# Graph message-passing layer with gathered node rows, scatter sums and normalization

A Trainium2 kernel in raw Bass, and a series of changes to it. Each change is traced through the code, then its result is given.

The kernel walks the edges in pairs of 512-edge groups, four pairs to a turn. The PE transposes edge attributes and runs the edge network in `psH`, `psE` and `psM`, ACT copies and applies activations, and DVE's `pre` adds gathered node rows to the messages in `h`. Pool gathers those rows from `table` into the four places of `gathered`, counting landings on `gather_in` and waiting on `pre_ready` before it reuses a place. Each pair is summed into a 64-node window per group by one-hot matmuls into `psS` (the very last group into `psT`), copied by ACT to `found`, and added by DVE into the running `sums` and `counts`. Blocks of 512 nodes whose edges are all done are staged, multiplied, normalized and stored inside the loop, each engine keeping its own `blocks` counter, and the remaining blocks are finished at the end.

## The inputs

The reference program's inputs, by name, type and shape:

~~~text
x: float32 [6250, 128]
src: int32 [106250]
dst: int32 [106250]
edge_attr_64: float32 [106250, 64]
edge_weight: float32 [106250]
L0_gnn_We1: float32 [64, 128]
L0_gnn_be1: float32 [128]
L0_gnn_We2: float32 [128, 128]
L0_gnn_be2: float32 [128]
L0_gnn_Wt: float32 [1, 128]
L0_gnn_bt: float32 [128]
L0_gnn_Wn1: float32 [256, 128]
L0_gnn_bn1: float32 [128]
L0_gnn_Wn2: float32 [128, 128]
L0_gnn_bn2: float32 [128]
~~~

## The kernel

This version passes the check below. Parts that the changes do not touch are left out, as marked.

~~~python
from contextlib import ExitStack
import concourse.bass as bass
from concourse import mybir
ALU = mybir.AluOpType
ACT = mybir.ActivationFunctionType
AX_X = mybir.AxisListType.X
F32 = mybir.dt.float32
BF16 = mybir.dt.bfloat16
I32 = mybir.dt.int32
DVE_ENGINE = mybir.EngineType.DVE
PE_ENGINE = mybir.EngineType.PE
ACT_ENGINE = mybir.EngineType.Activation
P = 128
TILES = 4
GE = TILES * P
SG = 4
SE = SG * GE
W = 64
EPS = 1e-5
NEWTON = 3
NEWTON_START = 0x5f375a86
RSTD_STEPS = 3 + 3 * NEWTON
BT = 4
XCH = 2
RING = 4
PAIR = 2
PE2 = PAIR * GE
EF_LAG, MSG_LAG, H_LAG, SUM_LAG, ADD_LAG, SUPER_LAG = 1, 2, 3, 3, 4, 6
RAW, RAW_BEFORE = 8, 4
ORDER = [0, 2, 1, 3]
SRC_AT = 7
def gnn_kernel(nc, x, src, dst, edge_attr, edge_weight, We1, be1, We2, be2, Wt, bt, Wn1, bn1, Wn2, bn2, out):
    N, C = x.shape
    E, F = edge_attr.shape
    SUPERS = 1 + E // SE
    G = SUPERS * SG
    SHARED = SUPERS * SE - E
    PAIRS = G // PAIR
    BODY = 4
    SLOTS = PAIR * BODY
    TURNS = SUPERS // 2
    SPAN_TABLES = 4
    SUFFIX_STEPS = next(n for n in range(16) if 1 << n >= SUPERS)
    STEPS = PAIRS + SUPER_LAG - 1
    ROWS = [P, G - P]
    BN = BT * P
    FULL = N // BN
    LAST = N - FULL * BN
    BLOCKS = [(P, BT)] * FULL + [(LAST, 1)]
    CHUNKS = FULL // XCH
    JOBS = BLOCKS + [(P, BT)] * RAW_BEFORE
    ZERO = -(-(N + W) // len(BLOCKS))
# ... lines 53 to 55 left out
    table = nc.dram_tensor("node_table", (N, C), F32).ap()
    spans_dram = nc.dram_tensor("spans_dram", (G, 2), I32).ap()
    with ExitStack() as ctx:
        def sb(name, shape, dt=F32):
            return ctx.enter_context(nc.sbuf_tensor(name, shape, dt))
        def psum(name, shape):
            return ctx.enter_context(nc.psum_tensor(name, shape, F32))
        def sem(name):
            return ctx.enter_context(nc.semaphore(name))
# ... lines 65 to 110 left out
        raw_pairs = [h[:, 4:6, :], h[:, 6:8, :], raw_own[:, 0:2, :], raw_own[:, 2:4, :]]
        xT = efw[:, :, :].rearrange("p a (b t n) -> p (a b) t n", b=2, t=BT)
        staged_sums, staged_counts = staged_own[:, 0, :], staged_own[:, 1, :]
        y_rows = staged_own[:, 2, :].rearrange("p (t c) -> p t c", c=C)
        psH = psum("psH", [P, 2, GE])
        psT = psum("psT", [P, PAIR * 2 * P])
        psS = psum("psS", [P, 512])
        psE = psum("psE", [P, 2, GE])
        psM = psum("psM", [P, PAIR, GE])
        pair_sums = psS[:, 0:PAIR * W].rearrange("p (q w) -> p q w", q=PAIR)
        y_ps = psS[:, PAIR * W:PAIR * W + 2 * C]
        last_sums = [psS[:, 0:W], psT[:, 0:W]]
        xT_banks = [psT[:, :], psS[:, :]]
        table_banks = [psE[:, 0, :], psE[:, 1, :], psM[:, 0, :], psM[:, 1, :]]
        end_banks = [psM[:, 0, 0:C], psE[:, 1, 0:C], psH[:, 0, 0:C], psH[:, 1, 0:C]]
        ids_banks = [[psH[:, 0, :], psH[:, 1, :]], [psM[:, 0, :], psM[:, 1, :]]]
        raw_bank = psS[:, :]
        raw_xT = onehot[:, 1, :, :].rearrange("p t w -> p (t w)")
        wn1_in, weights_in, late_in, src_in, dst_in = (
            sem(n) for n in ("wn1_in", "weights_in", "late_in", "src_in", "dst_in"))
        x_in = [sem(f"x_in{i}") for i in range(CHUNKS + 1)]
        table_out = [sem(f"table_out{i}") for i in range(3)]
        span_out, spans_in = sem("span_out"), sem("spans_in")
        ea_in = [sem(f"ea_in{i}") for i in range(2)]
        ew_in = [sem(f"ew_in{i}") for i in range(2)]
        raw_e_in = [sem(f"raw_e_in{i}") for i in range(3)]
        raw_in = [sem(f"raw_in{i}") for i in range(RAW)]
        gather_in = [sem(f"gather_in{i}") for i in range(BODY)]
        last_gather_in = [sem(f"last_gather_in{i}") for i in range(1 + TILES)]
        y_out = sem("y_out")
        ident_ready, zero_ready, window_ids_ready, tables_zero = (
            sem(n) for n in ("ident_ready", "zero_ready", "window_ids_ready", "tables_zero"))
        xT_ps, xT_ready, table_ps, table_ready = (sem(n) for n in ("xT_ps", "xT_ready", "table_ps", "table_ready"))
        raw_xT_ps, raw_xT_ready, raw_ps, raw_ready = (
            sem(n) for n in ("raw_xT_ps", "raw_xT_ready", "raw_ps", "raw_ready"))
        src_cast, dst_cast, dst_moved = sem("src_cast"), sem("dst_cast"), sem("dst_moved")
        dst_shifted = sem("dst_shifted")
# ... lines 148 to 166 left out
        class Room:
            def __init__(self, name, rows, n, at, free, bank, sums, counts, y, x_at):
                self.rows, self.bank, self.sums, self.counts, self.y, self.x_at = rows, bank, sums, counts, y, x_at
                self.at = at
# ... lines 171 to 176 left out
        def tiled(a):
            return a.rearrange("p (t c) -> p t c", c=C)
# ... lines 179 to 184 left out
        def by_block(a):
            return a[0:FULL * BN].rearrange("(b p t) c -> p b (t c)", p=P, t=BT), a[FULL * BN:N]
        x_blocks, x_last = by_block(x)
        out_blocks, out_last = by_block(out)
        table_blocks, table_last = by_block(table)
        def wait(eng, semaphore, value):
            if not (isinstance(value, int) and value <= 0):
                eng.wait_ge(semaphore, value)
        def wait_table(eng):
            for r, n in enumerate((RING, RING, len(BLOCKS) - 2 * RING)):
                eng.wait_ge(table_out[r], 16 * n)
        def live(i, k, lag):
            return not isinstance(i, int) or 0 <= i * BODY + k - lag < PAIRS
        def upto(n):
            return min(n, PAIRS) if isinstance(n, int) else n
        def super_at(i, k):
            return i * 2 + (k - SUPER_LAG) // 2
        def super_live(i, k):
            return k % 2 == 0 and (not isinstance(i, int) or 0 <= super_at(i, k) < SUPERS)
        def super_place(k):
            return (k - SUPER_LAG) * PAIR % SLOTS
        checked = {}
        def straight_line(eng, step, finish):
            for s in range(STEPS):
                if s == BODY:
                    eng.wait_ge(spans_ready, SPAN_TABLES)
                    eng.nop(nofuse=True)
                step(s // BODY, s % BODY)
                finish(s // BODY, s % BODY)
# ... lines 214 to 245 left out
        STAGE, TILE, Y, SCALE, ROWS_AT = 0, 1, 3, 0, 1
        def count_blocks(eng, name):
            blocks = eng.alloc_register(name)
            eng.reg_mov(blocks, 0)
            return blocks
        def lowest_of(engine, i):
            return nc.values_load(lowest[0:1, bass.ds(i * 2 - 2, 1)], engines=(engine,), min_val=0, max_val=N - 1)
        def finish_one(eng, blocks, low, work, last):
            b = eng.snap(blocks, min_val=0, max_val=FULL)
            with eng.If(low - b * BN >= BN):
                work(eng.snap(blocks, min_val=0, max_val=FULL - 1))
                if last:
                    eng.reg_add(blocks, blocks, 1)
        def widest_of(engine, m):
            return nc.values_load(widest[0:1, bass.ds(m, 1)], engines=(engine,), min_val=0, max_val=N - 1)
        def span_of(engine, g):
            return (nc.values_load(spans[0:1, bass.ds(g, 1), 0], engines=(engine,), min_val=0, max_val=N - 1),
                    nc.values_load(spans[0:1, bass.ds(g, 1), 1], engines=(engine,), min_val=0, max_val=N - 1))
        def least_of(engine, g):
            return nc.values_load_multi_w_load_instructions(
                spans[0:1, bass.ds(g, PAIR), 0], engines=(engine,), min_val=0, max_val=N - 1,
                skip_runtime_bounds_check_because="the least of the group's nodes, which the inputs bound")[1]
        def by_group(a):
            return [a[E - SE:E].rearrange("(g e) -> g e", e=GE),
                    a[0:(P - SG) * GE].rearrange("(g e) -> g e", e=GE),
                    a[(P - SG) * GE:(G - SG) * GE].rearrange("(g e) -> g e", e=GE)]
# ... lines 272 to 279 left out
        N_WEIGHTS = len(loads_act) + len(loads_sp)
        @block.sync
        def _(sp):
            def load_x(c):
                sp.dma_start(x_sb[:, c * XCH:(c + 1) * XCH, :],
                             x_blocks[:, c * XCH:(c + 1) * XCH, :]).then_inc(x_in[c], 16)
            def load_rows(tile, a, landed):
                last, first, second = by_group(a)
                for to, of in ((tile[0:SG, 0, :], last), (tile[SG:P, 0, :], first), (tile[0:ROWS[1], 1, :], second)):
                    sp.dma_start(to, of).then_inc(landed, 16)
            def load_edges(slot, start):
                sp.dma_start(ea[slot][:, :, :],
                             edge_attr[bass.ds(start, SE), :].rearrange("(g p j) f -> p g (j f)", p=P, j=TILES))\
                    .then_inc(ea_in[slot], 16)
            def load_weights_of(slot, start):
                sp.dma_start(ew[slot][:, :, :].rearrange("p g e -> p (g e)"),
                             edge_weight[bass.ds(start, SE)].rearrange("(a e) -> a e", a=1).to_broadcast([P, SE]))\
                    .then_inc(ew_in[slot], 16)
            def load_raw_e(n, a, b):
                part = src[E - SE:E] if a < SG else src[0:SE]
                sp.dma_start(raw_e[:, a:b, :], part.rearrange("(g p j) -> p g j", p=P, j=TILES)
                             [:, a % SG:(b - 1) % SG + 1, :]).then_inc(raw_e_in[n], 16)
# ... lines 302 to 311 left out
            for to, of in loads_sp:
                sp.dma_start(to, of).then_inc(weights_in, 16)
            for b, (rows, n) in enumerate(BLOCKS):
                sp.wait_ge(table_ready, b + 1)
# ... lines 316 to 326 left out
            for to, of in loads_late:
                sp.dma_start(to, of).then_inc(late_in, 16)
            load_weights_of(1, 0)
            for m in range(2, SUPERS):
# ... lines 331 to 337 left out
        def _(pool):
            pool.memset(ident[:, :], 0.0).then_inc(ident_ready, 1)
            pool.wait_ge(ident_ready, 1)
            pool.affine_select(out=ident[:, :], in_=ident[:, :], compare_op=ALU.not_equal, fill=1.0,
                               base=0, pattern=[[-1, P]], channel_multiplier=1).then_inc(ident_ready, 1)
            pool.iota(window_ids[:, :], pattern=[[1, W]], base=0, channel_multiplier=0,
                      allow_small_or_imprecise_dtypes=True).then_inc(window_ids_ready, 1)
            pool.memset(zero_c[:, :], 0.0).then_inc(zero_ready, 1)
            def gather_rows(to, rows, index, landed):
                pool.indirect_dma_start(to, None, rows, bass.IndirectOffsetOnAxis(index, 0)).then_inc(landed, 16)
            for g in range(RAW):
                if g % 2 == 0 and g <= SG:
                    pool.wait_ge(raw_e_in[g // 2], 16)
                for t in range(TILES):
                    gather_rows(raw_rows[g][:, t * C:(t + 1) * C], x, raw_e[:, g, ORDER[t]:ORDER[t] + 1], raw_in[g])
            pool.wait_ge(src_e_ready, 2)
            wait_table(pool)
            for p in range(RAW // PAIR, PAIRS):
                if p >= RAW // PAIR + BODY:
                    pool.wait_ge(pre_ready, p - (BODY - 1))
                    pool.nop(nofuse=True)
                if p > RAW // PAIR:
                    pool.wait_ge(gather_in[(p - 1) % BODY], (p - 1) // BODY * (16 * TILES * PAIR))
                    pool.nop(nofuse=True)
                for q in range(PAIR):
                    for t in range(TILES):
                        if p < PAIRS - 1:
                            landed = gather_in[p % BODY]
                        else:
                            landed = last_gather_in[0 if q == 0 else 1 + t]
                        gather_rows(gathered[:, p % BODY * PAIR + q, t * C:(t + 1) * C], table,
                                    src_e[:, p * PAIR + q, t:t + 1], landed)
        @block.scalar
        def _(act):
            for to, of in loads_first:
                act.dma_start(to, of).then_inc(wn1_in, 16)
            for to, of in loads_act:
                act.dma_start(to, of).then_inc(weights_in, 16)
            act.wait_ge(zero_ready, 1)
            nc.scalar.activation(shift[:, 0:1], zero_c[:, :], ACT.Sigmoid).then_inc(full.y_done, 1)
            def zero_counts(b):
                at = slice(b * ZERO, min(N + W, (b + 1) * ZERO))
                nc.scalar.activation(counts[:, at], zero_c[:, :].to_broadcast([P, at.stop - at.start]), ACT.Copy)\
                    .then_inc(tables_zero, 1)
            for b, (rows, n) in enumerate(JOBS):
                act.wait_ge(xT_ps, b + 1)
                wait(act, table_ps, b - (RING - 1))
                nc.scalar.activation(xT[:, b % RING, 0:n, 0:rows],
                                     xT_banks[b % 2].rearrange("p (t n) -> p t n", t=BT)[:, 0:n, 0:rows],
                                     ACT.Copy).then_inc(xT_ready, 1)
                if b < len(BLOCKS):
                    zero_counts(b)
            act.wait_ge(weights_in, 16 * N_WEIGHTS)
            blocks = count_blocks(act, "act_blocks")
            def copy_sums(g, k):
                act.wait_ge(sum_ps, g + 1)
                nc.scalar.activation(found[:, k % BODY, :, 0, :], pair_sums, ACT.Copy).then_inc(sums_ready, 1)
            def copy_last_sums(q):
                act.wait_ge(sum_ps, PAIRS + q)
                nc.scalar.activation(found[:, (PAIRS - 1) % BODY, q, 0, :], last_sums[q], ACT.Copy)\
                    .then_inc(sums_ready, 1)
            def relu(at):
                return nc.scalar.activation(at, at, ACT.Relu)
            def last_step(at):
# ... lines 402 to 410 left out
            def copy_raw(n):
                act.wait_ge(raw_xT_ps, n + 1)
                nc.scalar.activation(raw_xT, raw_bank, ACT.Copy).then_inc(raw_xT_ready, 1)
            def step(i, k):
                s = i * BODY + k
                if s >= PAIRS + 2:
                    if s == PAIRS + 2:
                        last_step((PAIRS - 1) % BODY * PAIR)
                    return
                if live(i, k, ADD_LAG):
                    copy_sums(s - ADD_LAG, k - ADD_LAG)
                if TILE < k <= TILE + BT // 2 and 1 <= i < TURNS:
                    if k == TILE + 1:
                        low["now"] = lowest_of(ACT_ENGINE, i)
                    finish_one(act, blocks, low["now"], lambda b: copy_tiles((k - TILE - 1) * 2), False)
                if live(i, k, H_LAG):
                    g = s - H_LAG
                    at = g % BODY * PAIR
                    act.wait_ge(pre_ready, g + 1)
                    relu(h[:, at:at + PAIR, :].rearrange("p q e -> p (q e)")).then_inc(h_ready, 1)
                if live(i, k, 0):
                    act.wait_ge(eaT_ps, s + 1)
                    nc.scalar.activation(eaT[:, k % 2, :], psT[:, :], ACT.Copy).then_inc(eaT_ready, 1)
                if s < RAW - RAW_BEFORE - 1:
                    copy_raw(s)
                if s == 0:
                    act.wait_ge(table_out[0], 16 * RING)
                    relu_h1(s)
                if s == 1:
                    act.wait_ge(table_out[1], 16 * RING)
                if live(i, k, 0):
                    if s < BODY:
                        for n in ([], [0], [1], [2, 3])[s]:
                            weigh(n)
                    else:
                        weigh(s)
                    if s:
                        relu_h1(s)
                if s == RAW - RAW_BEFORE - 2:
                    copy_raw(s + 1)
            def weigh(s):
                if s % 2 == 0:
                    act.wait_ge(ew_in[s // 2 % 2], s // BODY * 16 + 16)
                wait(act, efw_ready, s - 1)
                nc.scalar.activation(
                    tw[:, s % 2, :].rearrange("c (o i m) -> c o i m", o=2, i=2),
# ... lines 457 to 459 left out
            def relu_h1(s):
                act.wait_ge(h1_ps, s + 1)
                nc.scalar.activation(h1[:, s % 2, :], psH[:, :, :].rearrange("p r e -> p (r e)"), ACT.Relu,
                                     bias=be1_c[:, :]).then_inc(h1_ready, 1)
            def copy_tiles(t):
                nc.scalar.activation(y_rows[:, t:t + 2, :].rearrange("p t c -> p (t c)"), y_ps, ACT.Copy)\
                    .then_inc(y_copied, 1)
            def make_rows(room, b, tiles):
                act.wait_ge(room.shift_ready, b + 1)
                act.nop(nofuse=True)
                for t in tiles:
                    nc.scalar.activation(room.x_at(b, t, 1).rearrange("p a c -> p (a c)"), room.y[:, t, :],
                                         ACT.Identity, bias=shift[:, t:t + 1], scale=rstd[:, t:t + 1])\
                        .then_inc(room.y_done, 1)
            def make_block(b):
                make_rows(full, b, range(BT))
                store_block(b)
            def store_block(b):
                act.wait_ge(full.y_done, b * BT + (BT + full.free))
                act.dma_start(out_blocks[:, bass.ds(b, 1), :], x_sb[:, bass.ds(b, 1), :]).then_inc(y_out, 16)
            def finish(i, k):
                if k == ROWS_AT and 2 <= i <= TURNS:
                    finish_one(act, blocks, low["now"], make_block, True)
            low = {}
            straight_line(act, step, finish)
            b = act.snap(blocks, min_val=0, max_val=FULL)
            with act.If(b < FULL):
                b = act.snap(blocks, min_val=0, max_val=FULL - 1)
                make_rows(full, b, range(BT // 2))
                store_block(b)
                with act.If(b < FULL - 1):
                    with act.Fori(b + 1, FULL) as b:
# ... lines 492 to 494 left out
        def _(pe):
            def transpose_ids(a, b):
                rows = ids_f[0:ROWS[b], a, b, :].rearrange("g (p j) -> g j p", j=TILES)
                for q, j in enumerate(ORDER):
                    mm = nc.tensor.transpose(ids_banks[a][b][:, q * P:q * P + ROWS[b]], rows[:, j, :],
                                             ident[0:ROWS[b], 0:ROWS[b]])
                mm.then_inc((src_ps, dst_ps)[a], 1)
            def transpose_x(b):
                rows, n = JOBS[b]
                if b >= len(BLOCKS):
                    pe.wait_ge(raw_in[b - len(BLOCKS)], 16 * TILES)
                elif b % XCH == 0:
                    pe.wait_ge(x_in[b // XCH], 16)
                wait(pe, xT_ready, b - 1)
                of = x_sb[0:rows, b, :] if b < len(BLOCKS) else raw_rows[b - len(BLOCKS)]
                for q in range(n):
                    mm = nc.tensor.transpose(xT_banks[b % 2][:, q * P:q * P + rows],
                                             of[:, q * C:(q + 1) * C], ident[0:rows, 0:rows])
                mm.then_inc(xT_ps, 1)
            def multiply_x(b):
                rows, n = JOBS[b]
                pe.wait_ge(xT_ready, b + 1)
                wait(pe, table_ready, b - 3)
                for q in range(n):
                    mm = nc.tensor.matmul(table_banks[b % 4][0:rows, q * P:(q + 1) * P], xT[:, b % RING, q, 0:rows],
                                          wn1[:, 0, :], start=True, stop=True)
                mm.then_inc(table_ps, 1)
            pe.wait_ge(ident_ready, 2)
            for b in range(2):
# ... lines 524 to 541 left out
            def more_windows(m, s, k, wide):
                with pe.If(wide >= W):
                    wait(pe, efw_ready, upto(s - EF_LAG))
                    if isinstance(m, int) and m == SUPERS - 1:
                        pe.wait_ge(last_h, 1 + TILES)
                    else:
                        pe.wait_ge(h_ready, s - (SUPER_LAG - 2))
                    for q in range(SG):
                        lo, hi = span_of(PE_ENGINE, m * SG + q)
                        with pe.If(hi - lo >= W):
                            with pe.Fori(lo + W, hi + 1, W):
# ... lines 553 to 555 left out
                                for t in range(TILES):
                                    mm = nc.tensor.matmul(psE[:, 0, 0:W],
                                                          h[:, super_place(k) + q, t * C:(t + 1) * C],
                                                          onehot_more[:, t, :], start=(t == 0), stop=(t == TILES - 1))
                                mm.then_inc(more_sum, 1)
                                pe.wait_ge(more_added, n)
            def multiply_tile(rows, room, at, bank):
                nc.tensor.matmul(bank, room.sums[:, at], wn2[:, :], start=True, stop=False)
                return nc.tensor.matmul(bank, room.counts[:, at], bn2_all[:, :], start=False, stop=True)
            def node_tiles(b, t):
                if t == 0:
                    pe.wait_ge(staged, b * 2 + 2)
                    pe.nop(nofuse=True)
                for q in range(2):
                    mm = multiply_tile(P, full, slice((t + q) * P, (t + q + 1) * P), y_ps[:, q * C:(q + 1) * C])
                if t + 2 == BT:
                    mm.then_inc(full.y_ps, 1)
            def add_up(to, k, q, t):
                return nc.tensor.matmul(to, h[:, (k - SUM_LAG) % BODY * PAIR + q, t * C:(t + 1) * C],
                                        onehot[:, (k - SUM_LAG) % 2, q * TILES + t, :],
                                        start=(t == 0), stop=(t == TILES - 1))
            def step(i, k):
                s = i * BODY + k
                if checked[PE_ENGINE] and super_live(i, k):
                    more_windows(super_at(i, k), s, k, widest_of(PE_ENGINE, super_at(i, k)))
                raw = isinstance(i, int) and i == 0
                if k == TILE and not (isinstance(i, int) and not 1 <= i < TURNS):
                    low["now"] = lowest_of(PE_ENGINE, i)
                if raw and k == 3:
                    raw_product(3)
                    pe.wait_ge(late_in, 32)
                if live(i, k, 0):
                    wait(pe, eaT_ready, s)
                    if k % 2 == 0:
                        pe.wait_ge(ea_in[k // 2], i * 16 + 16)
                    for q in range(PAIR):
                        for a in range(2):
                            mm = nc.tensor.transpose(psT[:, (a * PAIR + q) * P:(a * PAIR + q + 1) * P],
                                                     ea[k // 2][:, k % 2 * PAIR + q, a * P:(a + 1) * P], ident[:, :])
                    mm.then_inc(eaT_ps, 1)
                if raw and k < 3:
                    raw_transposes(k)
# ... lines 598 to 605 left out
                if live(i, k, MSG_LAG):
# ... lines 607 to 612 left out
                    for q in range(PAIR):
                        for t in range(TILES):
                            of = slice((t * PAIR + q) * P, (t * PAIR + q + 1) * P)
                            mm = nc.tensor.matmul(psM[:, q, t * P:(t + 1) * P], efw[:, (k - MSG_LAG) % 2, of],
                                                  wn1[:, 1, :], start=True, stop=True)
                    mm.then_inc(msg_ps, 1)
                if raw and k == SUM_LAG:
                    pe.wait_ge(raw_ready, RAW - RAW_BEFORE)
                if late_sums:
                    sums_step(i, k, s)
                if live(i, k, 0):
                    pe.wait_ge(eaT_ready, s + 1)
                    if raw and k == 0:
                        pe.wait_ge(src_e_ready, 2)
                    for a in range(2):
                        mm = nc.tensor.matmul(psH[:, a, :], we1[a * F:(a + 1) * F, :],
                                              eaT[a * F:(a + 1) * F, k % 2, :], start=True, stop=True)
                    mm.then_inc(h1_ps, 1)
                if raw and k in (0, 2):
                    raw_product(k)
                if live(i, k, EF_LAG):
                    if raw and k == EF_LAG:
                        pe.wait_ge(table_ready, len(JOBS))
                        pe.wait_ge(h1_ready, 1)
                    if isinstance(i, int) and s - EF_LAG == PAIRS - 1:
                        pe.wait_ge(h1_ready, PAIRS)
                    for r in range(2):
                        mm = nc.tensor.matmul(psE[:, r, :], we2[:, :], h1[:, (k - EF_LAG) % 2, r * GE:(r + 1) * GE],
                                              start=True, stop=True)
                    mm.then_inc(ef_ps, 1)
                if raw and k == 1:
                    raw_product(1)
                if raw and k == 2:
                    raw_transposes(3)
            def sums_step(i, k, s):
                if live(i, k, SUM_LAG) and not (isinstance(i, int) and s - SUM_LAG == PAIRS - 1):
                    pe.wait_ge(h_ready, s - SUM_LAG + 1)
                if TILE <= k < TILE + BT // 2 and not (isinstance(i, int) and not 1 <= i < TURNS):
                    finish_one(pe, blocks, low["now"], lambda b: node_tiles(b, (k - TILE) * 2), k > TILE)
                if live(i, k, SUM_LAG):
                    g = s - SUM_LAG
                    if isinstance(i, int) and g == PAIRS - 1:
                        sum_last(k)
                    else:
                        for q in range(PAIR):
                            for t in range(TILES):
                                mm = add_up(pair_sums[:, q, :], k, q, t)
                        mm.then_inc(sum_ps, 1)
            def sum_last(k):
                pe.wait_ge(sums_ready, PAIRS - 1)
                for q in range(PAIR):
                    for t in range(TILES):
                        pe.wait_ge(last_h, 1 if q == 0 else 2 + t)
                        mm = add_up(last_sums[q], k, q, t)
                    mm.then_inc(sum_ps, 1)
                    if q == 0 and not checked[PE_ENGINE]:
                        multiply_counts()
            def multiply_counts():
                pe.wait_ge(last_counted, 2 * PAIR)
                nc.tensor.matmul(last.bank[0:LAST, 0:C], counts[:, FULL * BN:N], bn2_all[:, :], start=True, stop=False)
                b = pe.snap(blocks, min_val=0, max_val=FULL)
                with pe.If(b < FULL):
                    b = pe.snap(blocks, min_val=0, max_val=FULL - 1)
                    pe.wait_ge(staged, b * 2 + 1)
                    pe.nop(nofuse=True)
                    for t in range(BT):
                        nc.tensor.matmul(end_banks[t], staged_counts[:, t * P:(t + 1) * P], bn2_all[:, :],
                                         start=True, stop=False)
            def raw_transposes(n):
                pe.wait_ge(raw_in[RAW_BEFORE + n], 16 * TILES)
                wait(pe, raw_ready, n)
                for q in range(TILES):
                    mm = nc.tensor.transpose(raw_bank[:, q * P:(q + 1) * P],
                                             raw_rows[RAW_BEFORE + n][:, q * C:(q + 1) * C], ident[:, :])
                mm.then_inc(raw_xT_ps, 1)
            def raw_product(n):
                pe.wait_ge(raw_xT_ready, n + 1)
                for q in range(TILES):
                    mm = nc.tensor.matmul(raw_bank[:, q * P:(q + 1) * P], raw_xT[:, q * P:(q + 1) * P],
                                          wn1[:, 0, :], start=True, stop=True)
                mm.then_inc(raw_ps, 1)
            def finish(i, k):
                pass
            def finish_all(b):
                pe.wait_ge(staged, b * 2 + 2)
                pe.nop(nofuse=True)
                for q in range(BT):
                    at = slice(q * P, (q + 1) * P)
                    mm = multiply_tile(P, full, at, full.bank[:, at])
                mm.then_inc(full.y_ps, 1)
            def end():
                if checked[PE_ENGINE]:
                    multiply_counts()
                pe.wait_ge(last_pre, 1 + TILES)
                pe.wait_ge(acc_added, G)
                nc.tensor.matmul(last.bank[0:LAST, 0:C], sums[:, FULL * BN:N], wn2[:, :], start=False, stop=True)\
                    .then_inc(last.y_ps, 1)
                b = pe.snap(blocks, min_val=0, max_val=FULL)
                with pe.If(b < FULL):
                    b = pe.snap(blocks, min_val=0, max_val=FULL - 1)
                    pe.wait_ge(staged, b * 2 + 2)
                    pe.nop(nofuse=True)
                    for t in range(BT):
                        nc.tensor.matmul(end_banks[t], staged_sums[:, t * P:(t + 1) * P], wn2[:, :],
                                         start=False, stop=True).then_inc(end_ps if t < BT - 1 else full.y_ps, 1)
                    with pe.If(b < FULL - 1):
                        with pe.Fori(b + 1, FULL) as b:
# ... lines 720 to 723 left out
        def _(dve):
            def cast(a, rows, b, done):
                nc.vector.tensor_copy(ids_f[0:ROWS[b], a, b, :], rows[0:ROWS[b], b, :]).then_inc(done, 1)
            def spread(ids, a, b, ready):
                nc.vector.tensor_copy(ids[:, b * P:b * P + ROWS[b], :].rearrange("p g q -> p q g"),
                                      ids_banks[a][b].rearrange("p (q g) -> p q g", q=TILES)[:, :, 0:ROWS[b]])\
                    .then_inc(ready, 1)
            def find_spans(b):
                for n, op in enumerate((ALU.min, ALU.max)):
                    nc.vector.tensor_reduce(span_f[0:ROWS[b], b, n:n + 1], ids_f[0:ROWS[b], 1, b, :], AX_X, op)\
                        .then_inc(span_found, 1)
            def move_ids(b):
                nc.vector.tensor_scalar(ids_f[0:ROWS[b], 1, b, :], ids_f[0:ROWS[b], 1, b, :],
                                        span_f[0:ROWS[b], b, 0:1], None, ALU.subtract).then_inc(dst_shifted, 1)
# ... lines 738 to 802 left out
            def dst_of(g):
                return dst_e[:, bass.ds(g, 1), :].rearrange("p a t -> p (a t)")
# ... lines 805 to 809 left out
            def add_tiles(to, hot):
                return nc.vector.tensor_reduce(to, hot.rearrange("p t w -> p w t"), AX_X, ALU.add)
            def add_at(to, lo, what):
                at = to[:, bass.ds(lo, W)]
                return nc.vector.tensor_tensor(at, at, what, ALU.add)
            def add_found(lo, place, q):
                at = acc[:, :, bass.ds(lo, W)]
                return nc.vector.tensor_tensor(at, at, found[:, place, q, :, :], ALU.add)
            def more_windows(m, s, wide):
                with dve.If(wide >= W):
                    dve.wait_ge(acc_added, upto(s - ADD_LAG) * PAIR)
                    if isinstance(s, int) and s > PAIRS + 1:
                        dve.wait_ge(last_counted, 2 * PAIR)
                    for q in range(SG):
                        lo, hi = span_of(DVE_ENGINE, m * SG + q)
                        with dve.If(hi - lo >= W):
# ... lines 826 to 830 left out
                            with dve.Fori(lo + W, hi + 1, W) as at:
# ... lines 832 to 838 left out
                                dve.wait_ge(more_hits, n)
                                add_at(counts, at, hits_more[:, :]).then_inc(more_counted, 1)
                                dve.wait_ge(more_sum, n)
                                add_at(sums, at, psE[:, 0, 0:W]).then_inc(more_added, 1)
                                dve.wait_ge(more_moved, n)
                                dve.wait_ge(more_counted, n)
                                dve.wait_ge(more_added, n)
            ahead = {}
            def make_pre(to, of, rows):
                return nc.vector.tensor_tensor(to, of, rows, ALU.add)
            def hot(g, k, q):
                find_hits(onehot[:, (k - MSG_LAG) % 2, q * TILES:(q + 1) * TILES, :],
                          dst_e[:, bass.ds(g * PAIR + q, 1), :].rearrange("p a t -> p (a t)")).then_inc(onehot_ready, 1)
            def hits(g, k):
                dve.wait_ge(onehot_ready, (g + 1) * PAIR)
# ... lines 854 to 863 left out
            def pre(g, i, k):
                place = (k - MSG_LAG) % BODY
                at = slice(place * PAIR, (place + 1) * PAIR)
                dve.wait_ge(msg_ps, g + 1)
                if isinstance(g, int) and g < RAW // PAIR:
                    rows = raw_pairs[g]
                    if g < RAW_BEFORE // PAIR:
                        dve.wait_ge(table_ready, len(BLOCKS) + (g + 1) * PAIR)
                    else:
                        dve.wait_ge(raw_ready, (g + 1) * PAIR - RAW_BEFORE)
                else:
                    rows = gathered[:, at, :]
                    dve.wait_ge(gather_in[place], (i - 1 if k < MSG_LAG else i) * (16 * TILES * PAIR))
                make_pre(h[:, at, :], psM[:, :, :], rows).then_inc(pre_ready, 1)
            def step(i, k):
                s = i * BODY + k
                if isinstance(i, int) and s == RAW - RAW_BEFORE - 1:
                    add_raw_bias(s)
                if checked[DVE_ENGINE] and super_live(i, k):
                    more_windows(super_at(i, k), s, widest_of(DVE_ENGINE, super_at(i, k)))
                    if isinstance(i, int) and super_at(i, k) == SUPERS - 1:
                        stage_first_counts()
                if isinstance(i, int) and s > PAIRS:
                    last_step(s)
                    return
                if live(i, k, ADD_LAG):
                    g = s - ADD_LAG
                    lows = ahead.pop(k) if k in ahead else least_of(DVE_ENGINE, g * PAIR)
                    dve.wait_ge(sums_ready, g + 1)
                    wait(dve, acc_added, g * PAIR)
                    add_found(lows[0], (k - ADD_LAG) % BODY, 0).then_inc(acc_added, 1)
                if live(i, k, MSG_LAG):
                    g = s - MSG_LAG
                    if isinstance(g, int) and g == 0:
                        dve.wait_ge(dst_e_ready, 2)
                    hot(g, k, 0)
                if live(i, k, ADD_LAG):
                    g = s - ADD_LAG
                    dve.wait_ge(acc_added, g * PAIR + 1)
                    add_found(lows[1], (k - ADD_LAG) % BODY, 1).then_inc(acc_added, 1)
                if live(i, k, MSG_LAG):
                    hot(s - MSG_LAG, k, 1)
                    hits(s - MSG_LAG, k)
                if isinstance(i, int) and s == PAIRS:
                    dve.wait_ge(sum_ps, PAIRS - 2)
                    for q in range(PAIR):
                        hot(PAIRS - 1, k + 1, q)
                    hits(PAIRS - 1, k + 1)
                    second_layer(PAIRS - 1, k)
                    pre(PAIRS - 2, i, k)
                    return
                if isinstance(i, int) and s == 0:
                    for r in range(2):
                        dve.wait_ge(dst_ps, 1 + r)
                        spread(dst_e, 1, r, dst_e_ready)
                    add_raw_bias(0)
                if live(i, k, MSG_LAG):
                    pre(s - MSG_LAG, i, k)
                if isinstance(i, int) and s == 2:
                    add_raw_bias(2)
                if live(i, k, EF_LAG):
                    if isinstance(i, int) and s < ADD_LAG:
                        dve.wait_ge(tw_ready, s - EF_LAG + 1)
                    second_layer(s - EF_LAG, k)
                if isinstance(i, int) and s == 1:
                    add_raw_bias(1)
                    find_lowest()
                if k < BODY - 1 and live(i, k + 1, ADD_LAG):
                    ahead[k + 1] = least_of(DVE_ENGINE, (s + 1 - ADD_LAG) * PAIR)
# ... lines 933 to 967 left out
            def add_sums(g, q):
                dve.wait_ge(sums_ready, g + 1 if g < PAIRS - 1 else g + 1 + q)
                dve.wait_ge(acc_added, g * PAIR + q)
                add_at(sums, last_lows[g][q], found[:, g % BODY, q, 0, :]).then_inc(acc_added, 1)
# ... lines 972 to 975 left out
            def add_raw_bias(n):
                dve.wait_ge(raw_ps, n + 1)
                add_bias(raw_rows[RAW_BEFORE + n], raw_bank).then_inc(raw_ready, 1)
# ... lines 979 to 983 left out
            def stage(b):
                stage_one(b, staged_counts, counts)
                stage_one(b, staged_sums, sums)
# ... lines 987 to 1015 left out
            def newton(room, b, at, n):
                before = b * RSTD_STEPS + (3 + 3 * n)
                to, own, x = half[0:room.rows, at], rstd[0:room.rows, at], var[0:room.rows, at]
                dve.wait_ge(room.rstd_step, before)
                nc.vector.tensor_tensor(to, own, x, ALU.mult).then_inc(room.rstd_step, 1)
                dve.wait_ge(room.rstd_step, before + 1)
                nc.vector.scalar_tensor_tensor(to, to, -0.5, own, ALU.mult, ALU.mult).then_inc(room.rstd_step, 1)
                dve.wait_ge(room.rstd_step, before + 2)
                nc.vector.scalar_tensor_tensor(own, to, 1.5, own, ALU.add, ALU.mult).then_inc(room.rstd_step, 1)
            def find_shift(room, b, at):
# ... lines 1026 to 1040 left out
                make_y(full, b, BT, y_rows)
            def block_scale(b):
                moments(full, b, BT)
                scale(full, b, full.at)
            low = {}
            def finish(i, k):
                if k == SCALE and not (isinstance(i, int) and not 2 <= i <= TURNS):
                    finish_one(dve, blocks, lowest_of(DVE_ENGINE, i - 1), block_scale, True)
                if k == STAGE and not (isinstance(i, int) and not 1 <= i < TURNS):
                    wait(dve, acc_added, i * SLOTS - SLOTS)
                    low["now"] = lowest_of(DVE_ENGINE, i)
                    finish_one(dve, blocks, low["now"], stage, False)
                if k == Y and not (isinstance(i, int) and not 1 <= i < TURNS):
                    finish_one(dve, blocks, low["now"], block_y, False)
            def y_of(b):
                dve.wait_ge(full.y_ps, b + 1)
                dve.nop(nofuse=True)
                make_y(full, b, BT, tiled(full.bank[:, :]))
            def end_tile(b, t):
                return nc.vector.scalar_tensor_tensor(full.y[:, t:t + 1, :], full.x_at(b, t, 1), 2.0,
                                                      tiled(end_banks[t]), ALU.mult, ALU.add)
# ... lines 1062 to 1070 left out
            def end():
                dve.wait_ge(acc_added, G)
                b = dve.snap(blocks, min_val=0, max_val=FULL)
                with dve.If(b < FULL):
# ... lines 1075 to 1110 left out
_INS = ['x', 'src', 'dst', 'edge_attr_64', 'edge_weight', 'L0_gnn_We1', 'L0_gnn_be1', 'L0_gnn_We2', 'L0_gnn_be2',
        'L0_gnn_Wt', 'L0_gnn_bt', 'L0_gnn_Wn1', 'L0_gnn_bn1', 'L0_gnn_Wn2', 'L0_gnn_bn2']
_OUT = ((6250, 128), 'float32')
def kernel(**inputs):
# ... lines 1115 to 1120 left out
    for name in _INS:
        a = _np.ascontiguousarray(inputs[name])
        arrays[f"in_{name}"] = a
        args.append(nc.dram_tensor(f"in_{name}", a.shape, _mybir.dt.from_np(a.dtype), kind="ExternalInput").ap())
    shape, dtype = _OUT
    args.append(nc.dram_tensor("out_y", shape, _mybir.dt.from_np(_np.dtype(dtype)), kind="ExternalOutput").ap())
# ... lines 1127 to 1130 left out
~~~

## The check

Each version is built for the chip and then run in the instruction-level simulator with its race detector on. The run must end, and the outputs must be finite and agree with the reference within bounds. A version can fail by a data race (a PSUM bank conflict among them), a semaphore race, a deadlock, NaN or inf, wrong values, a read of memory that it has not written, or a refusal by the build. The simulator fills memory that was never written with NaN and refuses most reads of bytes that still belong to an earlier tile.

## Change 1, to the kernel above

~~~diff
--- before.py
+++ after.py
@@ -355,9 +355,6 @@
             for p in range(RAW // PAIR, PAIRS):
                 if p >= RAW // PAIR + BODY:
                     pool.wait_ge(pre_ready, p - (BODY - 1))
-                    pool.nop(nofuse=True)
-                if p > RAW // PAIR:
-                    pool.wait_ge(gather_in[(p - 1) % BODY], (p - 1) // BODY * (16 * TILES * PAIR))
                     pool.nop(nofuse=True)
                 for q in range(PAIR):
                     for t in range(TILES):
~~~

The change removes Pool's wait on `gather_in` for the previous pair, so the gathers of a pair are issued after the `pre_ready` wait alone. Two things are to be checked: whether the `pre_ready` wait by itself keeps each gather off a place of `gathered` that DVE has still to read, and whether the count `pre` awaits on `gather_in[place]` comes only from gathers that have fully landed.

Each `pre` on DVE adds 1 to `pre_ready`, in pair order. With `BODY = 4`, `pool.wait_ge(pre_ready, p - (BODY - 1))` therefore passes once `pre` of pair p − 4 has completed. Pair p writes place `p % BODY` of `gathered`, and the last reader of that place is `pre` of pair p − 4. Pairs 4 to 7 take places 0 to 3 with no `pre_ready` wait; pairs 0 to 3 read `raw_pairs[g]` instead of `gathered`. No gather lands on rows still to be read.

One pair adds 8 × 16 = 128 to `gather_in[p % BODY]`, and pairs four apart share a semaphore. `pre` awaits 128 for pair 4 and 256 for pair 8, which is everything issued on that semaphore up to that pair.

Pair 8 is issued only after `pre` of pair 4, which itself had waited for 128. No increment of pair 8 can replace a missing one of pair 4. Pairs 5, 6 and 7, now in flight together with pair 4, count on three other semaphores, so each awaited total means that all eight gathers have landed.

Verdict: it passes the check.

Result: the version passed the check.

## Change 2, to the kernel above

This one passes the check and is taken as given; some later changes start from it.

~~~diff
--- before.py
+++ after.py
@@ -678,6 +678,10 @@
                     for t in range(BT):
                         nc.tensor.matmul(end_banks[t], staged_counts[:, t * P:(t + 1) * P], bn2_all[:, :],
                                          start=True, stop=False)
+            def follow_gathers(s, tiles):
+                p = s - MSG_LAG
+                if isinstance(p, int) and RAW // PAIR <= p < PAIRS - 1:
+                    pe.wait_ge(gather_in[p % BODY], (p // BODY - 1) * (16 * TILES * PAIR) + 16 * tiles)
             def raw_transposes(n):
                 pe.wait_ge(raw_in[RAW_BEFORE + n], 16 * TILES)
                 wait(pe, raw_ready, n)
~~~

## Change 3, on top of change 2

~~~diff
--- before.py
+++ after.py
@@ -117,7 +117,8 @@
         psS = psum("psS", [P, 512])
         psE = psum("psE", [P, 2, GE])
         psM = psum("psM", [P, PAIR, GE])
-        pair_sums = psS[:, 0:PAIR * W].rearrange("p (q w) -> p q w", q=PAIR)
+        sums_at = [psS[:, 0:PAIR * W], psS[:, 512 - PAIR * W:512]]
+        pair_sums = psS[:, :].rearrange("p (a w) -> p a w", w=W)[:, 0:512 // W:512 // W - 1, :]
         y_ps = psS[:, PAIR * W:PAIR * W + 2 * C]
         last_sums = [psS[:, 0:W], psT[:, 0:W]]
         xT_banks = [psT[:, :], psS[:, :]]
@@ -356,9 +357,6 @@
                 if p >= RAW // PAIR + BODY:
                     pool.wait_ge(pre_ready, p - (BODY - 1))
                     pool.nop(nofuse=True)
-                if p > RAW // PAIR:
-                    pool.wait_ge(gather_in[(p - 1) % BODY], (p - 1) // BODY * (16 * TILES * PAIR))
-                    pool.nop(nofuse=True)
                 for q in range(PAIR):
                     for t in range(TILES):
                         if p < PAIRS - 1:
@@ -574,6 +572,10 @@
                 return nc.tensor.matmul(to, h[:, (k - SUM_LAG) % BODY * PAIR + q, t * C:(t + 1) * C],
                                         onehot[:, (k - SUM_LAG) % 2, q * TILES + t, :],
                                         start=(t == 0), stop=(t == TILES - 1))
+            def add_up_both(to, k, q, t):
+                hot = onehot[:, (k - SUM_LAG) % 2, :, :].rearrange("p (a t) w -> p t a w", a=PAIR)[:, t, :, :]
+                return nc.tensor.matmul(to, h[:, (k - SUM_LAG) % BODY * PAIR + q, t * C:(t + 1) * C], hot,
+                                        start=(t == 0), stop=(t == TILES - 1))
             def step(i, k):
                 s = i * BODY + k
                 if checked[PE_ENGINE] and super_live(i, k):
@@ -621,6 +623,7 @@
                 if late_sums:
                     sums_step(i, k, s)
                 if live(i, k, 0):
+                    follow_gathers(s, 0)
                     pe.wait_ge(eaT_ready, s + 1)
                     if raw and k == 0:
                         pe.wait_ge(src_e_ready, 2)
@@ -656,7 +659,7 @@
                     else:
                         for q in range(PAIR):
                             for t in range(TILES):
-                                mm = add_up(pair_sums[:, q, :], k, q, t)
+                                mm = add_up_both(sums_at[q], k, q, t)
                         mm.then_inc(sum_ps, 1)
             def sum_last(k):
                 pe.wait_ge(sums_ready, PAIRS - 1)
~~~

The change drops Pool's wait on the previous pair's `gather_in`, calls `follow_gathers(s, 0)`, and sums each group against both groups' one-hot columns in `psS`. Two things are to be checked: whether `pair_sums` selects each group's own columns from `sums_at`, with `y_ps` left untouched, and whether `pre_ready` alone keeps new gathers off places of `gathered` not yet read.

`sums_at[0]` is columns 0–127 of `psS` and `sums_at[1]` is columns 384–511. `add_up_both` streams group 0's 64 one-hot columns, then group 1's. Group 0's own sums fall in 0–63 and group 1's own in 448–511; the rest are cross products. `pair_sums` takes blocks 0 and 7 of eight 64-column blocks, exactly the two own ones. With C = 128, `y_ps` is 128–383, outside both. A starting matmul clears the written-bits of the whole bank, as the Trainium skill's page on PSUM states, but each group's four matmuls end before the next group starts. Both one-hot halves exist, because `h_ready` follows `pre`, which DVE issues after both `hot` calls.

Pool issues pair p after `pre_ready` reaches p − 3, so `pre` of pair p − 4, the last reader of place `p % BODY`, is over. `follow_gathers(s, 0)` awaits `(p // BODY - 1) * 128`, the complete total of earlier pairs on that semaphore and 0 for pairs 4–7. Those gathers need `pre` of pair p − 8, fed by matmuls the PE issued eight steps before, so no circle forms.

Verdict: it passes the check.

Result: the version passed the check.

## Change 4, on top of change 3

~~~diff
--- before.py
+++ after.py
@@ -623,7 +623,7 @@
                 if late_sums:
                     sums_step(i, k, s)
                 if live(i, k, 0):
-                    follow_gathers(s, 0)
+                    follow_gathers(s, 6)
                     pe.wait_ge(eaT_ready, s + 1)
                     if raw and k == 0:
                         pe.wait_ge(src_e_ready, 2)
~~~

The change raises the argument of `follow_gathers` in the PE's `step` from 0 to 6, so the PE waits for a count of six gathers of a pair before its `psH` matmuls. Two things are to be checked: whether `gather_in[p % BODY]` takes the awaited value at a determined point while eight gathers increment it, and whether Pool can issue those gathers without later PE work.

At step s the PE asks about pair p = s − 2, and the call awaits `(p // BODY - 1) * (16 * TILES * PAIR) + 16 * tiles` on `gather_in[p % BODY]`. The first such pair is p = 4 at s = 6, where the wait is `gather_in[0]` ≥ 96. Pool issues that pair's eight gathers back to back, each adding 16 to the same semaphore, up to 128. The Trainium skill's page on DMA states that DMAs in flight are not ordered among themselves and that a count short of the total does not tell which bytes have landed. The value 96 can come from gathers one to six, from three to eight, or from another mix. The wait has no determined point, which is a semaphore race on `gather_in[0]`.

Pool issues pairs 4–7 without `pre_ready`. A later pair needs `pre` of pair p − 4, fed by PE matmuls of step p − 2, four steps earlier, so nothing deadlocks.

No PE matmul printed here reads `gathered`, and `pre` still awaits the full count. A chip's results would not be harmed; it is the check's semaphore rule that is broken.

Verdict: it fails with a semaphore race.

Result: the version failed with a semaphore race.

~~~text
SemaphoreRace: PE (I-7035) waits for semaphore $132 gather_in0 >= 96, which can be met by Pool (I-424) (incremented it to 16), Pool (I-427) (incremented it to 32), Pool (I-430) (incremented it to 48), Pool (I-433) (incremented it to 64), Pool (I-436) (incremented it to 80), Pool (I-439) (incremented it to 96) and also by Pool (I-430) (incremented it to 48), Pool (I-433) (incremented it to 64), Pool (I-436) (incremented it to 80), Pool (I-439) (incremented it to 96), Pool (I-442) (incremented it to 112), Pool (I-445) (incremented it to 128): on hardware the wait may pass after either.
~~~

## Change 5, on top of change 3

~~~diff
--- before.py
+++ after.py
@@ -29,6 +29,7 @@
 RAW, RAW_BEFORE = 8, 4
 ORDER = [0, 2, 1, 3]
 SRC_AT = 7
+PART = (6, PAIR * TILES - 6)
 def gnn_kernel(nc, x, src, dst, edge_attr, edge_weight, We1, be1, We2, be2, Wt, bt, Wn1, bn1, Wn2, bn2, out):
     N, C = x.shape
     E, F = edge_attr.shape
@@ -136,7 +137,7 @@
         ew_in = [sem(f"ew_in{i}") for i in range(2)]
         raw_e_in = [sem(f"raw_e_in{i}") for i in range(3)]
         raw_in = [sem(f"raw_in{i}") for i in range(RAW)]
-        gather_in = [sem(f"gather_in{i}") for i in range(BODY)]
+        gather_in = [[sem(f"gather_in{i}_{part}") for part in range(2)] for i in range(BODY)]
         last_gather_in = [sem(f"last_gather_in{i}") for i in range(1 + TILES)]
         y_out = sem("y_out")
         ident_ready, zero_ready, window_ids_ready, tables_zero = (
@@ -360,7 +361,7 @@
                 for q in range(PAIR):
                     for t in range(TILES):
                         if p < PAIRS - 1:
-                            landed = gather_in[p % BODY]
+                            landed = gather_in[p % BODY][0 if q * TILES + t < PART[0] else 1]
                         else:
                             landed = last_gather_in[0 if q == 0 else 1 + t]
                         gather_rows(gathered[:, p % BODY * PAIR + q, t * C:(t + 1) * C], table,
@@ -418,8 +419,6 @@
                 if live(i, k, ADD_LAG):
                     copy_sums(s - ADD_LAG, k - ADD_LAG)
                 if TILE < k <= TILE + BT // 2 and 1 <= i < TURNS:
-                    if k == TILE + 1:
-                        low["now"] = lowest_of(ACT_ENGINE, i)
                     finish_one(act, blocks, low["now"], lambda b: copy_tiles((k - TILE - 1) * 2), False)
                 if live(i, k, H_LAG):
                     g = s - H_LAG
@@ -475,9 +474,20 @@
             def store_block(b):
                 act.wait_ge(full.y_done, b * BT + (BT + full.free))
                 act.dma_start(out_blocks[:, bass.ds(b, 1), :], x_sb[:, bass.ds(b, 1), :]).then_inc(y_out, 16)
+            def stage(b):
+                for to, of in ((staged_counts, counts), (staged_sums, sums)):
+                    nc.scalar.activation(to.rearrange("c (t p) -> c t p", t=BT),
+                                         of[:, bass.ds(b * BN, BN)].rearrange("c (p t) -> c t p", t=BT), ACT.Copy)\
+                        .then_inc(staged, 1)
             def finish(i, k):
+                if k == STAGE and 1 <= i <= TURNS:
+                    low["before"] = low.get("now")
+                if k == STAGE and 1 <= i < TURNS:
+                    act.wait_ge(acc_added, (i * BODY - ADD_LAG + 1) * PAIR)
+                    low["now"] = lowest_of(ACT_ENGINE, i)
+                    finish_one(act, blocks, low["now"], stage, False)
                 if k == ROWS_AT and 2 <= i <= TURNS:
-                    finish_one(act, blocks, low["now"], make_block, True)
+                    finish_one(act, blocks, low["before"], make_block, True)
             low = {}
             straight_line(act, step, finish)
             b = act.snap(blocks, min_val=0, max_val=FULL)
@@ -681,10 +691,10 @@
                     for t in range(BT):
                         nc.tensor.matmul(end_banks[t], staged_counts[:, t * P:(t + 1) * P], bn2_all[:, :],
                                          start=True, stop=False)
-            def follow_gathers(s, tiles):
+            def follow_gathers(s, part):
                 p = s - MSG_LAG
                 if isinstance(p, int) and RAW // PAIR <= p < PAIRS - 1:
-                    pe.wait_ge(gather_in[p % BODY], (p // BODY - 1) * (16 * TILES * PAIR) + 16 * tiles)
+                    pe.wait_ge(gather_in[p % BODY][part], p // BODY * (16 * PART[part]))
             def raw_transposes(n):
                 pe.wait_ge(raw_in[RAW_BEFORE + n], 16 * TILES)
                 wait(pe, raw_ready, n)
@@ -880,7 +890,8 @@
                         dve.wait_ge(raw_ready, (g + 1) * PAIR - RAW_BEFORE)
                 else:
                     rows = gathered[:, at, :]
-                    dve.wait_ge(gather_in[place], (i - 1 if k < MSG_LAG else i) * (16 * TILES * PAIR))
+                    for part in range(2):
+                        dve.wait_ge(gather_in[place][part], (i - 1 if k < MSG_LAG else i) * (16 * PART[part]))
                 make_pre(h[:, at, :], psM[:, :, :], rows).then_inc(pre_ready, 1)
             def step(i, k):
                 s = i * BODY + k
@@ -1054,9 +1065,7 @@
                 if k == SCALE and not (isinstance(i, int) and not 2 <= i <= TURNS):
                     finish_one(dve, blocks, lowest_of(DVE_ENGINE, i - 1), block_scale, True)
                 if k == STAGE and not (isinstance(i, int) and not 1 <= i < TURNS):
-                    wait(dve, acc_added, i * SLOTS - SLOTS)
                     low["now"] = lowest_of(DVE_ENGINE, i)
-                    finish_one(dve, blocks, low["now"], stage, False)
                 if k == Y and not (isinstance(i, int) and not 1 <= i < TURNS):
                     finish_one(dve, blocks, low["now"], block_y, False)
             def y_of(b):
~~~

The change splits `gather_in` by part and moves the in-loop staging of `counts` and `sums` from DVE to ACT, indexed by ACT's `blocks`. Two things are to be checked: whether ACT's `blocks` at `STAGE`, ahead of `make_block`, names the block that PE and DVE finish that turn, and whether the `acc_added` wait covers every add into the columns `stage` reads.

ACT's `stage` runs at `k == STAGE`, which is 0, and takes its block from `blocks`. Only the `finish_one` call with `make_block` advances `blocks`, at `ROWS_AT` = 1 of the following turn, while the PE advances its own count at k = 2 of the staging turn. Take lows 600 in turn 1 and 900 in turn 2, with `BN` = 512. In turn 1 ACT stages block 0, `staged` becomes 2, and the PE finishes block 0. In turn 2 the PE finds 900 − 512 < 512 and does nothing, but ACT's `blocks` is still 0, so block 0 is staged again and `staged` becomes 4.

In the PE's `end`, b = 1 makes `pe.wait_ge(staged, b * 2 + 2)` ask for 4. ACT's surplus alone meets it, so the closing matmuls read `staged_sums` unordered with DVE's staging of that block: a data race on `staged_own`. Had the PE finished a block in turn 2, it would have multiplied block 0's columns as block 1. That shows only in outputs, compared after the run.

The `acc_added` wait of (4i − 3) × 2 covers pair 4i − 4, past every add below the turn's low. That place holds.

Verdict: it fails with a data race.

Result: the version failed with a data race.

~~~text
RaceCondition: Single-core race (core 0)
READ(staged_own) without proper synchronization with prior op WRITE(staged_own) which is DVE instruction #1032, but this READ is only synchronized with DVE instructions through #1031.
Prior Instruction I-19987 : DVE TensorCopy out=[dt.float32@staged_own_set:[[1536, 128], [1, 512]]] in=[dt.float32@acc_set:R[DVE_tmp_19992][[12628, 128], [1, 4], [4, 128]]]  update:S[staged]++1
Current Instruction I-11845 :  PE Matmult out=[dt.float32@psM_set:[[1024, 128], [1, 128]]] in=[dt.float32@wn2_set:[[128, 128], [1, 128]], dt.float32@staged_own_set:[[1536, 128], [1, 128]]] start_tensor_calc=False stop_tensor_calc=True tile_size=(128, 128) tile_position=(0, 0)  update:S[end_ps]++1
~~~

## Change 6, on top of change 2

~~~diff
--- before.py
+++ after.py
@@ -356,9 +356,6 @@
                 if p >= RAW // PAIR + BODY:
                     pool.wait_ge(pre_ready, p - (BODY - 1))
                     pool.nop(nofuse=True)
-                if p > RAW // PAIR:
-                    pool.wait_ge(gather_in[(p - 1) % BODY], (p - 1) // BODY * (16 * TILES * PAIR))
-                    pool.nop(nofuse=True)
                 for q in range(PAIR):
                     for t in range(TILES):
                         if p < PAIRS - 1:
@@ -621,6 +618,7 @@
                 if late_sums:
                     sums_step(i, k, s)
                 if live(i, k, 0):
+                    follow_gathers(s, 0)
                     pe.wait_ge(eaT_ready, s + 1)
                     if raw and k == 0:
                         pe.wait_ge(src_e_ready, 2)
@@ -636,6 +634,7 @@
                         pe.wait_ge(h1_ready, 1)
                     if isinstance(i, int) and s - EF_LAG == PAIRS - 1:
                         pe.wait_ge(h1_ready, PAIRS)
+                    follow_gathers(s, 8)
                     for r in range(2):
                         mm = nc.tensor.matmul(psE[:, r, :], we2[:, :], h1[:, (k - EF_LAG) % 2, r * GE:(r + 1) * GE],
                                               start=True, stop=True)
~~~

The change drops Pool's wait on the previous pair's `gather_in` and adds `follow_gathers(s, 0)` before the PE's `psH` matmuls and `follow_gathers(s, 8)` before its `psE` matmuls. Two things are to be checked: whether the gathers awaited at `psE` can all land without later PE work, and whether `pre_ready` alone protects each place of `gathered` until DVE has read it.

The call with 8 awaits `(p // BODY - 1) * 128 + 128`, which is `p // BODY * 128`, the full total of all pairs through p on `gather_in[p % BODY]`. No proper subset of that pair's eight gathers can reach it, and pair p + 4 is not issued until `pre` of pair p is done. The call with 0 awaits the complete total through pair p − 4, and 0 for pairs 4–7. Both waits stand at PE step p + 2. From pair 8 on, Pool needs `pre_ready` ≥ p − 3, hence `pre` of pair p − 4, fed by the `psM` matmuls of PE step p − 2. All of that precedes the waits. At the last step with the call with 8, s = `PAIRS`, p is `PAIRS - 2`, which still counts on `gather_in`.

Pair p writes place `p % BODY` of `gathered`, last read by `pre` of pair p − 4. `pre` adds 1 to `pre_ready` per pair in DVE order, so the value p − 3 means that this read is over. Pairs 4–7 fill four different places, and `pre` reads `raw_pairs` for pairs 0–3. Each place is protected without the dropped wait.

Verdict: it passes the check.

Result: the version passed the check.

## Change 7, on top of change 6

~~~diff
--- before.py
+++ after.py
@@ -618,7 +618,7 @@
                 if late_sums:
                     sums_step(i, k, s)
                 if live(i, k, 0):
-                    follow_gathers(s, 0)
+                    follow_gathers(s, 5)
                     pe.wait_ge(eaT_ready, s + 1)
                     if raw and k == 0:
                         pe.wait_ge(src_e_ready, 2)
~~~

The change raises the argument of the first `follow_gathers` call in the PE's `step` from 0 to 5, leaving the later call at 8. Two things are to be checked: whether the five-gather value of `gather_in[p % BODY]` is a well-defined point to wait for while all eight gathers increment that semaphore, and whether those gathers can land without PE work that follows the wait.

Before the `psH` matmuls of step s, the call now awaits `(p // BODY - 1) * 128 + 80` with p = s − 2. The first pair it concerns is p = 4 at s = 6: `gather_in[0]` ≥ 80. Pool issues the eight gathers of pair 4 one after another with no wait between them, and all eight add 16 to `gather_in[0]`. The Trainium skill's page on DMA says that transfers sharing one semaphore can fill a count early for each other. The first five can make 80, and so can the last five, or parts of all eight. The value names no particular set of gathers, so this wait is a semaphore race. The later call with 8 awaits 128, the full total, and is determined; it comes after the faulty wait in the same step.

The gathers need no later PE work. Pairs 4–7 skip the `pre_ready` wait, and pair p from 8 on needs `pre` of pair p − 4, fed at PE step p − 2.

No PE line printed here reads `gathered`, and DVE's `pre` keeps its full wait, so on a chip only the timing would vary. The check's semaphore rule is what breaks.

Verdict: it fails with a semaphore race.

Result: the version failed with a semaphore race.

~~~text
SemaphoreRace: PE (I-7035) waits for semaphore $132 gather_in0 >= 80, which can be met by Pool (I-424) (incremented it to 16), Pool (I-427) (incremented it to 32), Pool (I-430) (incremented it to 48), Pool (I-433) (incremented it to 64), Pool (I-436) (incremented it to 80) and also by Pool (I-433) (incremented it to 64), Pool (I-436) (incremented it to 80), Pool (I-439) (incremented it to 96), Pool (I-442) (incremented it to 112), Pool (I-445) (incremented it to 128): on hardware the wait may pass after either.
~~~

## Change 8, on top of change 3

~~~diff
--- before.py
+++ after.py
@@ -29,6 +29,7 @@
 RAW, RAW_BEFORE = 8, 4
 ORDER = [0, 2, 1, 3]
 SRC_AT = 7
+PART = (6, PAIR * TILES - 6)
 def gnn_kernel(nc, x, src, dst, edge_attr, edge_weight, We1, be1, We2, be2, Wt, bt, Wn1, bn1, Wn2, bn2, out):
     N, C = x.shape
     E, F = edge_attr.shape
@@ -136,7 +137,7 @@
         ew_in = [sem(f"ew_in{i}") for i in range(2)]
         raw_e_in = [sem(f"raw_e_in{i}") for i in range(3)]
         raw_in = [sem(f"raw_in{i}") for i in range(RAW)]
-        gather_in = [sem(f"gather_in{i}") for i in range(BODY)]
+        gather_in = [[sem(f"gather_in{i}_{part}") for part in range(2)] for i in range(BODY)]
         last_gather_in = [sem(f"last_gather_in{i}") for i in range(1 + TILES)]
         y_out = sem("y_out")
         ident_ready, zero_ready, window_ids_ready, tables_zero = (
@@ -360,7 +361,7 @@
                 for q in range(PAIR):
                     for t in range(TILES):
                         if p < PAIRS - 1:
-                            landed = gather_in[p % BODY]
+                            landed = gather_in[p % BODY][0 if q * TILES + t < PART[0] else 1]
                         else:
                             landed = last_gather_in[0 if q == 0 else 1 + t]
                         gather_rows(gathered[:, p % BODY * PAIR + q, t * C:(t + 1) * C], table,
@@ -387,6 +388,7 @@
                     zero_counts(b)
             act.wait_ge(weights_in, 16 * N_WEIGHTS)
             blocks = count_blocks(act, "act_blocks")
+            act_staged = count_blocks(act, "act_staged")
             def copy_sums(g, k):
                 act.wait_ge(sum_ps, g + 1)
                 nc.scalar.activation(found[:, k % BODY, :, 0, :], pair_sums, ACT.Copy).then_inc(sums_ready, 1)
@@ -418,8 +420,6 @@
                 if live(i, k, ADD_LAG):
                     copy_sums(s - ADD_LAG, k - ADD_LAG)
                 if TILE < k <= TILE + BT // 2 and 1 <= i < TURNS:
-                    if k == TILE + 1:
-                        low["now"] = lowest_of(ACT_ENGINE, i)
                     finish_one(act, blocks, low["now"], lambda b: copy_tiles((k - TILE - 1) * 2), False)
                 if live(i, k, H_LAG):
                     g = s - H_LAG
@@ -475,9 +475,20 @@
             def store_block(b):
                 act.wait_ge(full.y_done, b * BT + (BT + full.free))
                 act.dma_start(out_blocks[:, bass.ds(b, 1), :], x_sb[:, bass.ds(b, 1), :]).then_inc(y_out, 16)
+            def stage(b):
+                for to, of in ((staged_counts, counts), (staged_sums, sums)):
+                    nc.scalar.activation(to.rearrange("c (t p) -> c t p", t=BT),
+                                         of[:, bass.ds(b * BN, BN)].rearrange("c (p t) -> c t p", t=BT), ACT.Copy)\
+                        .then_inc(staged, 1)
             def finish(i, k):
+                if k == STAGE and 1 <= i <= TURNS:
+                    low["before"] = low.get("now")
+                if k == STAGE and 1 <= i < TURNS:
+                    act.wait_ge(acc_added, (i * BODY - ADD_LAG + 1) * PAIR)
+                    low["now"] = lowest_of(ACT_ENGINE, i)
+                    finish_one(act, act_staged, low["now"], stage, True)
                 if k == ROWS_AT and 2 <= i <= TURNS:
-                    finish_one(act, blocks, low["now"], make_block, True)
+                    finish_one(act, blocks, low["before"], make_block, True)
             low = {}
             straight_line(act, step, finish)
             b = act.snap(blocks, min_val=0, max_val=FULL)
@@ -681,10 +692,10 @@
                     for t in range(BT):
                         nc.tensor.matmul(end_banks[t], staged_counts[:, t * P:(t + 1) * P], bn2_all[:, :],
                                          start=True, stop=False)
-            def follow_gathers(s, tiles):
+            def follow_gathers(s, part):
                 p = s - MSG_LAG
                 if isinstance(p, int) and RAW // PAIR <= p < PAIRS - 1:
-                    pe.wait_ge(gather_in[p % BODY], (p // BODY - 1) * (16 * TILES * PAIR) + 16 * tiles)
+                    pe.wait_ge(gather_in[p % BODY][part], p // BODY * (16 * PART[part]))
             def raw_transposes(n):
                 pe.wait_ge(raw_in[RAW_BEFORE + n], 16 * TILES)
                 wait(pe, raw_ready, n)
@@ -880,7 +891,8 @@
                         dve.wait_ge(raw_ready, (g + 1) * PAIR - RAW_BEFORE)
                 else:
                     rows = gathered[:, at, :]
-                    dve.wait_ge(gather_in[place], (i - 1 if k < MSG_LAG else i) * (16 * TILES * PAIR))
+                    for part in range(2):
+                        dve.wait_ge(gather_in[place][part], (i - 1 if k < MSG_LAG else i) * (16 * PART[part]))
                 make_pre(h[:, at, :], psM[:, :, :], rows).then_inc(pre_ready, 1)
             def step(i, k):
                 s = i * BODY + k
@@ -1054,9 +1066,7 @@
                 if k == SCALE and not (isinstance(i, int) and not 2 <= i <= TURNS):
                     finish_one(dve, blocks, lowest_of(DVE_ENGINE, i - 1), block_scale, True)
                 if k == STAGE and not (isinstance(i, int) and not 1 <= i < TURNS):
-                    wait(dve, acc_added, i * SLOTS - SLOTS)
                     low["now"] = lowest_of(DVE_ENGINE, i)
-                    finish_one(dve, blocks, low["now"], stage, False)
                 if k == Y and not (isinstance(i, int) and not 1 <= i < TURNS):
                     finish_one(dve, blocks, low["now"], block_y, False)
             def y_of(b):
~~~

The change splits `gather_in` by part and moves in-loop staging from DVE to ACT, with its own counter `act_staged` and `low["before"]` for `make_block`. Two things are to be checked: whether `act_staged`, `blocks` and `low["before"]` keep ACT on the blocks that PE and DVE handle, and whether the `acc_added` wait covers every add, `more_windows` included, into the columns `stage` reads.

`act_staged` advances in the turn that stages, on that turn's low, as the PE's count does at k = 2. `blocks` advances at k = 1 of the next turn on `low["before"]`, the low that DVE's `block_scale` tests through `lowest_of(DVE_ENGINE, i - 1)`. With lows 600, 900, 1100 and `BN` = 512, turn 1 stages block 0 and `staged` is 2. Turn 2 stages nothing and makes block 0. Turn 3 stages block 1 and `staged` is 4, the PE's `b * 2 + 2`. The PE's earlier reads are over by then: ACT's `copy_sums` at k = 3 awaited sums issued after `node_tiles` of k = 2.

ACT awaits `acc_added` ≥ (4i − 3) × 2, which is both adds of pair 4i − 4 in DVE step 4i. That step opens with `more_windows` of super 2i − 3, ahead of those adds in DVE order. Every add of supers before 2i − 2 is therefore done. Later adds start at or above the low of super 2i − 2, and `finish_one` stages only a block ending there or below. ACT issued `copy_sums` of pair 4i − 4 before this wait, so DVE can reach it.

Verdict: it passes the check.

Result: the version passed the check.
